# A change to a kernel

A Trainium2 kernel in raw Bass. Each change is traced through the code before it is run; then its result is given, and at the end why.

## The inputs

From the reference program:

~~~python
kernel_name = 'mk_prb_d1_jaxref_r8_51bd08'
~~~

The reference program's inputs, by name, type and shape:

~~~text
L0_attn_x: float32 [16, 256, 128]
L0_attn_W_q: float32 [128, 128]
L0_attn_W_k: float32 [128, 128]
L0_attn_W_v: float32 [128, 128]
L0_attn_W_o: float32 [128, 128]
L0_attn_gn_weight: float32 [128]
L0_attn_gn_bias: float32 [128]
L0_ffn_norm_w: float32 [128]
L0_ffn_w_macro: float32 [4, 128]
L0_ffn_w_micro: float32 [4, 2, 128]
L0_ffn_w1: float32 [8, 256, 128]
L0_ffn_w2: float32 [8, 128, 256]
~~~

## The kernel

This version passes the check below. Parts that the changes do not touch are left out, as marked.

~~~python
from contextlib import ExitStack
import concourse.bass as bass
from concourse import mybir
F32 = mybir.dt.float32
F32R = mybir.dt.float32r
ALU = mybir.AluOpType
ACT = mybir.ActivationFunctionType
AX_X = mybir.AxisListType.X
P = 128
B, T, D = 16, 256, 128
H = 16
DH = D // H
GH = 4
G = H // GH
TB = T // P
ITEM = 512
TI = ITEM // P
NI = B * T // ITEM
SLOTS = 2 * NI
E = 8
NG, PG = 4, 2
F = 256
FC = F // P
K = E * FC
LAG = 3
RING = 4
NR = NG + E
# ... lines 28 to 43 stand in the diff
GN_OPS = 10
def constants():
    import numpy as np
    c = np.zeros((P, NCONST), np.float32)
    def put(name, a):
        lo, hi = CONST[name]
        c[:, lo:hi] = np.asarray(a, np.float64).reshape(a.shape[0], -1)
# ... lines 51 to 60 left out
    put("kdecay", g ** -t)
    q = g ** t / np.sqrt(DH)
    mask = ((head % GH)[:, None, None] == np.arange(GH)[None, :, None]).astype(float)
    put("qdecay", mask * q[:, None, :])
# ... lines 65 to 71 stand in the diff
def wait(eng, sem, value):
    if isinstance(value, int) and value <= 0:
        return
    eng.wait_ge(sem, value)
def program(nc, x, w_q, w_k, w_v, w_o, gn_weight, gn_bias, norm_w, w_macro, w_micro, w1, w2, const, out):
    z_dram = nc.dram_tensor("z_rounds", (2 * NI * ITEM, D), F32, kind="Internal").ap()
    xa_dram = nc.dram_tensor("x_plus_attn", (B * T, D), F32, kind="Internal").ap()
    c_dram = nc.dram_tensor("combine", (SLOTS * E * TI, P), F32, kind="Internal").ap()
    x_rows = x.rearrange("b t d -> (b t) d")
    out_rows = out.rearrange("b t d -> (b t) d")
    def item_rows(rows, i):
        return rows[bass.ds(i * ITEM, ITEM), :].rearrange("(t p) d -> p t d", p=P)
    def batch_rows(rows, b):
        return rows[bass.ds(b * T, T), :].rearrange("(t p) d -> p t d", p=P)
    with ExitStack() as ctx:
        def sb(name, shape, dt=F32):
            return ctx.enter_context(nc.sbuf_tensor(name, shape, dt))
        def bank(name):
            return ctx.enter_context(nc.psum_tensor(name, [P, 512], F32))
        def sem(name):
            return ctx.enter_context(nc.semaphore(name))
        cst = sb("cst", [P, NCONST])
        def const_of(name):
            return cst[:, CONST[name][0]:CONST[name][1]]
        ident = const_of("ident")
        vecs = sb("vecs", [P, 3])
        norm_col, gnw_col, gnb_col = (vecs[:, n:n + 1] for n in range(3))
# ... lines 99 to 106 stand in the diff
        w2lo = sb("w2lo", [P, K, P], F32R)
        xall = sb("xall", [P, LNC, LNT, D])
        w1nat = sb("w1nat", [P, K, D])
        w2nat_sb = sb("w2nat", [P, E, F])
        w2nat = w2nat_sb[:]
        def w2nat_block(c):
            return w2nat_sb[:, c // FC, (c % FC) * P:(c % FC + 1) * P]
        stats = sb("stats", [P, LNC, LNT, 6])
        ln = sb("ln", [P, LNC, 6, LNT])
        zt = sb("zt", [P, TI, D])
        zn = sb("zn", [P, TI, D])
        ms = sb("ms", [P, 2, TI])
# ... lines 119 to 124 stand in the diff
        combine = sb("combine_tok", [P, NG, PG, TI])
        combine_T = sb("combine_T", [E * TI, P])
        cbc = sb("cbc", [P, 2, E, ITEM])
        hf = sb("hf", [P, RING, ITEM])
# ... lines 129 to 135 left out
        xt = sb("xt", [P, TB, D])
        xres = sb("xres", [P, TB, D])
# ... lines 138 to 141 left out
        vpad = sb("vpad", [P, TB, G, GH, GH, DH])
# ... lines 143 to 146 left out
        gst = sb("gst", [P, 6])
        gsq = sb("gsq", [P, 3])
        gmv = sb("gmv", [P, 2])
        ghm = sb("ghm", [P, 2])
        gv = sb("gv", [P, 4])
        ynT = sb("ynT", [P, T])
        xa_out = sb("xa_out", [P, TB, D])
# ... lines 154 to 159 stand in the diff
        s_rnat = sem("s_rnat")
        s_w1nat = sem("s_w1nat")
        s_w2nat = sem("s_w2nat")
        s_xall = [sem(f"s_xall{n}") for n in range(LNC)]
        s_zt = sem("s_zt")
        s_xt = sem("s_xt")
        s_xres = sem("s_xres")
# ... lines 167 to 169 left out
        s_z_stored = sem("s_z_stored")
        s_xa_stored = sem("s_xa_stored")
        s_c_stored = sem("s_c_stored")
        s_wtp = sem("s_wtp")
# ... lines 174 to 180 stand in the diff
        s_ms = sem("s_ms")
        s_rstd = sem("s_rstd")
        s_zn = sem("s_zn")
# ... lines 184 to 189 stand in the diff
        s_tanh = sem("s_tanh")
        s_cT = sem("s_cT")
        s_cT_sb = sem("s_cT_sb")
# ... lines 193 to 199 left out
        s_fin = sem("s_fin")
# ... lines 201 to 212 left out
        s_A = sem("s_A")
        s_av = sem("s_av")
        s_gn = sem("s_gn")
        s_gn_ps = sem("s_gn_ps")
        s_gn_mean = sem("s_gn_mean")
        s_gn_ms = sem("s_gn_ms")
        s_gn_pow = sem("s_gn_pow")
        s_yn = sem("s_yn")
        s_wo = sem("s_wo")
        s_wo_sb = sem("s_wo_sb")
        s_zero = sem("s_zero")
        def slots_of(eng, slot, pairs_alone=0):
# ... lines 225 to 233 left out
            slot(SLOTS - 1, 1, second=True, last=True)
        block = ctx.enter_context(nc.Block())
        @block.sync
        def _(sp):
# ... lines 238 to 258 stand in the diff
                rows = c_dram[bass.ds(j * (E * TI), E * TI), :]
                sp.dma_start(rows, combine_T[:]).then_inc(s_c_stored, 16)
                wait(sp, s_prod, prods)
                sp.wait_ge(s_c_stored, at(j, 16, 16))
# ... lines 263 to 269 stand in the diff
                    sp.wait_ge(s_xa_stored, (i - NI) * 32 + 32)
                    sp.dma_start(xa_in[:], item_rows(xa_dram, i - NI)).then_inc(s_xa_in, 16)
            def finish_store(i, second):
                if second:
                    sp.wait_ge(s_fin_out, at(i - NI, 1, 1))
                else:
# ... lines 276 to 298 stand in the diff
            sp.wait_ge(s_xa_stored, 16 * B)
# ... lines 300 to 324 stand in the diff
                wait(pe, s_cT_sb, at(j, 1, 0))
                for t in range(TI):
                    mm = pe.transpose(pp[:, t * P:(t + 1) * P], zn[:, t, :], ident)
# ... lines 328 to 339 stand in the diff
                pe.transpose(pp[0:E * TI, 0:P], combine[:].rearrange("p g k t -> p (g k t)"), ident)\
                    .then_inc(s_cT, 1)
            def expert_up(i, par, k):
                if k == 0:
                    pe.wait_ge(s_zlo, at(i, 1, 1))
                wait(pe, s_hhi, at(i, K, k - 1))
# ... lines 346 to 348 left out
                pe.matmul(o, w1hi[:, k, :], zlo[:, par, :], start=False, stop=True).then_inc(s_up, 1)
            def expert_down(i, k):
                e, first = k // FC, k % FC == 0
                pe.wait_ge(s_hlo, at(i, K, k + 1))
                if first:
                    wait(pe, s_prod, at(i, E, e - 1))
                o = down[e % 2][:, :]
                pe.matmul(o, w2hi[:, k, :], hhi[:, k % RING, :], start=first, stop=False)
                pe.matmul(o, w2lo[:, k, :], hhi[:, k % RING, :], start=False, stop=False)
                pe.matmul(o, w2hi[:, k, :], hlo[:, k % RING, :], start=False, stop=not first)\
# ... lines 359 to 377 stand in the diff
                for t in range(TB):
                    mm = pe.matmul(m0[:, t * T:(t + 1) * T], xT[:, t * P:(t + 1) * P],
                                   wT[:, 1:3, :].rearrange("p a n -> p (a n)"), start=True, stop=True)
                mm.then_inc(s_vk, 1)
            def ret_state(i):
                pe.wait_ge(s_k0, at(i, 1, 1))
                pe.wait_ge(s_v_sb, at(i, V_COPIES, V_COPIES))
                pe.wait_ge(s_qk_sb, at(i, QK_OPS, QK_OPS))
                pe.matmul(m1[:, 0:P], k0[:], v0[:], start=True, stop=True).then_inc(s_state, 1)
            def ret_score(i, t, g):
                o = (m0, m1)[g % 2]
                if t == 0 and g == 1:
                    pe.wait_ge(s_state_sb, at(i, 1, 1))
                n = t * G + g
                if n >= 2:
                    pe.wait_ge(s_A, at(i, TB * G, n - 1))
                rows = slice(32 * g, 32 * g + 32)
                pe.matmul(o[:, :], kT[rows, t * P:(t + 1) * P], qblk[rows, :, t * P:(t + 1) * P],
                          start=True, stop=True, tile_position=(32 * g, 0)).then_inc(s_score, 1)
            def ret_av(i, t):
# ... lines 398 to 404 stand in the diff
                    for g in range(G):
                        mm = pe.matmul(yy[32 * g:32 * g + 32, t * P:(t + 1) * P],
                                       vpad[:, t, g, h, :, :].rearrange("p a b -> p (a b)"),
                                       A[:, t, g, h, :], start=(t == 0 and h == 0), stop=(h == GH - 1),
                                       tile_position=(0, 32 * g), skip_group_check=True)
# ... lines 410 to 426 stand in the diff
                    if k >= LAG:
                        expert_down(i, k - LAG)
                    elif not first:
                        expert_down(i - 1, k - LAG + K)
                    if k == 0:
                        ret_transpose(i)
                    if k == 1:
                        ret_qk(i)
# ... lines 435 to 466 stand in the diff
            act.dma_start(rnat[0:NG, :], w_macro).then_inc(s_rnat, 16)
            act.dma_start(rnat[NG:NR, :], w_micro.rearrange("g e d -> (g e) d")).then_inc(s_rnat, 16)
            act.dma_start(vecs[:, 0:1], norm_w.rearrange("(p o) -> p o", o=1)).then_inc(s_vecs, 16)
            act.dma_start(vecs[:, 1:2], gn_weight.rearrange("(p o) -> p o", o=1)).then_inc(s_vecs, 16)
# ... lines 471 to 492 stand in the diff
                act.activation(rt[:, 7, :], rt[:, 3, :], ACT.Abs).then_inc(s_tanh, 1)
                act.wait_ge(s_tanh, at(j, 3, 2))
                act.activation(rt[:, 8, :], rt[:, 7, :], ACT.Tanh, scale=0.5).then_inc(s_tanh, 1)
            def prep_combine(j):
                act.wait_ge(s_cT, at(j, 1, 1))
                wait(act, s_c_stored, at(j, 16, 0))
                act.activation(combine_T[:], pp[0:E * TI, 0:P], ACT.Copy).then_inc(s_cT_sb, 1)
            def hidden(i, k):
                act.wait_ge(s_up, at(i, K, k + 1))
                wait(act, s_hlo, at(i, K, k + 1 - RING))
                act.activation(hf[:, k % RING, :], up[k % 2][:, :], ACT.Silu).then_inc(s_hf, 1)
                wait(act, s_down, at(i, K, k + 1 - RING))
                act.activation(hhi[:, k % RING, :], up[k % 2][:, :], ACT.Silu).then_inc(s_hhi, 1)
            def ret_xT(i):
                act.wait_ge(s_xT, at(i, 1, 1))
                wait(act, s_vk, at(i, 1, 0))
                act.activation(xT[:], m0[:, 0:T], ACT.Copy).then_inc(s_xT_sb, 1)
            def ret_v(i):
                act.wait_ge(s_vk, at(i, 1, 1))
                wait(act, s_av, at(i, TB, 0))
                for t in range(TB):
                    src = m0[:, t * T + P:(t + 1) * T].rearrange("p (g h d) -> p g h d", g=G, h=GH)
                    flat = vpad[:, t].rearrange("p g h a d -> p g (h a) d")[:, :, ::GH + 1, :]
                    act.activation(flat, src, ACT.Copy).then_inc(s_v_sb, 1)
                act.activation(v0[:], m0[:, P:T], ACT.Copy).then_inc(s_v_sb, 1)
            def ret_norm(i):
                act.wait_ge(s_gn, at(i, GN_OPS, GN_OPS))
# ... lines 520 to 529 stand in the diff
                    if k == 0:
# ... lines 531 to 589 stand in the diff
                dve.wait_ge(s_ms, at(j, 2, 1))
                dve.tensor_scalar(ms[:, 1, :], ms[:, 0, :], 1.0 / D, RMS_EPS, ALU.mult, ALU.add)\
                    .then_inc(s_ms, 1)
            def prep_low(j, par):
                dve.wait_ge(s_zhi, at(j, 1, 1))
                dve.scalar_tensor_tensor(out=zlo[:, par, :], in0=pp[:, :], scalar=norm_col,
                                         in1=zhi[:, par, :].bitcast(F32), op0=ALU.mult, op1=ALU.subtract)\
# ... lines 597 to 603 stand in the diff
                return rt[:, n, 0:TI]
            def wide(ap):
                return ap.unsqueeze(2).broadcast_to([P, TI, NG])
            def router(j, part):
                m = logit[:, :, 0:NG]
                u = logit[:, :, NG:NR].rearrange("p t (g k) -> p t g k", k=PG)
                def need(n):
                    dve.wait_ge(s_router, at(j, ROUTER_OPS, n))
                if part == 0:
                    dve.wait_ge(s_logit_sb, at(j, 1, 1))
# ... lines 614 to 690 left out
            def finish(i, second):
                dve.wait_ge(s_fin, at(i, 1, 1))
                dve.wait_ge(s_base, at(i, 16, 16))
                dve.wait_ge(s_z_stored, (i + LNC) * 16)
                flat = res[:].rearrange("p t d -> p (t d)")
                dve.tensor_tensor(flat, pp[:, :], base[:].rearrange("p t d -> p (t d)"), ALU.add)\
                    .then_inc(s_fin_sum, 1)
                if second:
                    dve.wait_ge(s_fin_sum, at(i, 1, 1))
                    dve.wait_ge(s_xa_in, at(i - NI, 16, 16))
                    dve.tensor_tensor(flat, flat, xa_in[:].rearrange("p t d -> p (t d)"), ALU.add)\
                        .then_inc(s_fin_out, 1)
# ... lines 703 to 708 left out
                dve.tensor_tensor(q1[:], m1[:, P:T], const_of("qdecay_plain"), ALU.mult).then_inc(s_qk_sb, 1)
                dve.tensor_tensor(kT[:], m1[:, T:2 * T], const_of("kdecay"), ALU.mult).then_inc(s_qk_sb, 1)
            def ret_k0(i):
                dve.wait_ge(s_v_sb, at(i, V_COPIES, V_COPIES))
                dve.tensor_tensor(k0[:], m0[:, 0:P], const_of("kdecay_tok"), ALU.mult).then_inc(s_k0, 1)
            def ret_state(i):
                dve.wait_ge(s_state, at(i, 1, 1))
                dve.tensor_tensor(state[:], m1[:, 0:P], const_of("headmask"), ALU.mult)\
                    .then_inc(s_state_sb, 1)
            def ret_mask(i, n):
                dve.wait_ge(s_score, at(i, TB * G, n + 1))
                t, g = n // G, n % G
                src = (m0, m1)[g % 2][:, :].rearrange("p (h q) -> p h q", h=GH)
                dve.tensor_tensor(A[:, t, g], src, const_of("causal").unsqueeze(1).broadcast_to([P, GH, P]),
                                  ALU.mult).then_inc(s_A, 1)
            def ret_stats(i):
                dve.wait_ge(s_av, at(i, TB, TB))
                dve.bn_stats(gst[:], yy[:, 0:T]).then_inc(s_gn, 1)
                dve.wait_ge(s_gn, at(i, GN_OPS, 1))
                me, ve, mo, vo = gst[:, 1:2], gst[:, 2:3], gst[:, 4:5], gst[:, 5:6]
                dve.tensor_scalar(ghm[:, 0:1], me, mo, 0.5, ALU.add, ALU.mult).then_inc(s_gn, 1)
                dve.tensor_tensor(gsq[:, 0:1], me, me, ALU.mult).then_inc(s_gn, 1)
                dve.tensor_scalar(gsq[:, 1:2], ve, vo, 1.0 / T, ALU.add, ALU.mult).then_inc(s_gn, 1)
                dve.wait_ge(s_gn, at(i, GN_OPS, 3))
                dve.scalar_tensor_tensor(out=gsq[:, 2:3], in0=mo, scalar=mo, in1=gsq[:, 0:1],
                                         op0=ALU.mult, op1=ALU.add).then_inc(s_gn, 1)
                dve.wait_ge(s_gn, at(i, GN_OPS, 5))
                dve.scalar_tensor_tensor(out=ghm[:, 1:2], in0=gsq[:, 2:3], scalar=0.5, in1=gsq[:, 1:2],
# ... lines 737 to 743 stand in the diff
                dve.scalar_tensor_tensor(out=gv[:, 1:2], in0=gmv[:, 1:2], scalar=LN_EPS, in1=gv[:, 0:1],
                                         op0=ALU.add, op1=ALU.subtract).then_inc(s_gn, 1)
            def ret_affine(i):
                dve.wait_ge(s_gn_pow, at(i, 1, 1))
                dve.tensor_tensor(gv[:, 2:3], gst[:, 0:1], gnw_col, ALU.mult).then_inc(s_gn, 1)
                dve.wait_ge(s_gn, at(i, GN_OPS, 9))
                dve.tensor_tensor(gst[:, 1:2], gmv[:, 0:1], gv[:, 2:3], ALU.mult).then_inc(s_gn_ms, 1)
                dve.wait_ge(s_gn_ms, at(i, 1, 1))
                dve.tensor_tensor(gv[:, 3:4], gnb_col, gst[:, 1:2], ALU.subtract).then_inc(s_gn, 1)
            def ret_residual(i):
# ... lines 754 to 766 stand in the diff
                    if k % 2 == 0:
                        if k >= 4:
# ... lines 769 to 823 stand in the diff
                if e > 1:
# ... lines 825 to 848 stand in the diff
        "L0_attn_gn_bias", "L0_ffn_norm_w", "L0_ffn_w_macro", "L0_ffn_w_micro", "L0_ffn_w1", "L0_ffn_w2"]
def kernel(**inputs):
# ... lines 851 to 866 left out
~~~

## The check

Each version is built for the chip and then run in the instruction-level simulator with its race detector on. The run must end, and the outputs must be finite and agree with the reference within bounds. A version can fail by a data race, a semaphore race, a deadlock, NaN or inf, wrong values, a read of memory that it has not written, or a refusal by the build. The simulator fills memory that was never written with NaN and refuses most reads of bytes that still belong to an earlier tile.

## Change 1, to the kernel above

~~~diff
--- before.py
+++ after.py
@@ -28,16 +28,19 @@
 LN_EPS = 1e-5
 RMS_EPS = 1e-6
 TOPK_EPS = 1e-9
-LNC = 4
+LNC = NI
 LNT = B * T // P // LNC
 CONST = {}
 _at = 0
-for _name, _w in (("ident", P), ("causal", P), ("headmask", P), ("headmean", P), ("kdecay_tok", P),
-                  ("kdecay", T), ("qdecay", GH * T), ("qdecay_plain", P),
-                  ("earlier", NG * NG), ("wins_needed", NG), ("minus_half", 64)):
+for _name, _w in (("ident", P), ("earlier", NG * NG), ("wins_needed", NG), ("minus_half", 8),
+                  ("qdecay", GH * T), ("kdecay", T), ("kdecay_tok", P), ("qdecay_plain", P),
+                  ("headmask", P), ("causal", P), ("headmean", P)):
     CONST[_name] = (_at, _at + _w)
     _at += _w
 NCONST = _at
+NFIRST = CONST["qdecay"][0]
+WGROUPS = 2 + 2 * K // 4
+LN_BEFORE = 3
 ROUTER_OPS = 24
 V_COPIES = 3
 QK_OPS = 3
@@ -65,7 +68,7 @@
     put("qdecay_plain", q[:, P:T])
     put("earlier", np.tile((np.arange(NG)[:, None] > np.arange(NG)[None, :]).astype(float)[None], (P, 1, 1)))
     put("wins_needed", np.tile(np.arange(NG)[None] - 1.0, (P, 1)))
-    put("minus_half", np.full((P, 64), -0.5))
+    put("minus_half", np.full((P, 8), -0.5))
     return c
 def at(i, per_slot, nth):
     return i * per_slot + nth
@@ -99,8 +102,8 @@
         wnat = sb("wnat", [P, 4, D])
         rnat = sb("rnat", [NR, D])
         wT = sb("wT", [P, 4, D])
-        rhi = sb("rhi", [P, NR], F32R)
-        rlo = sb("rlo", [P, NR], F32R)
+        rhi = sb("rhi", [P, P], F32R)
+        rlo = sb("rlo", [P, P], F32R)
         w1hi = sb("w1hi", [P, K, P], F32R)
         w1lo = sb("w1lo", [P, K, P], F32R)
         w2hi = sb("w2hi", [P, K, P], F32R)
@@ -119,6 +122,7 @@
         rstd = sb("rstd", [P, TI])
         zhi = sb("zhi", [P, 2, ITEM], F32R)
         zlo = sb("zlo", [P, 2, ITEM], F32R)
+        lgT = sb("lgT", [P, ITEM])
         logit = sb("logit", [P, TI, NR])
         rt = sb("rt", [P, 24, TI * NG])
         beats = sb("beats", [P, 3, TI, NG, NG])
@@ -154,6 +158,8 @@
         up = [bank(f"up{n}") for n in range(2)]
         down = [bank(f"down{n}") for n in range(2)]
         m0, m1, pp, yy = bank("m0"), bank("m1"), bank("pp"), bank("yy")
+        wbank = up + down
+        s_const0 = sem("s_const0")
         s_const = sem("s_const")
         s_vecs = sem("s_vecs")
         s_wnat = sem("s_wnat")
@@ -174,7 +180,7 @@
         s_whi = sem("s_whi")
         s_wlo = sem("s_wlo")
         s_ln = sem("s_ln")
-        s_ln_chain = sem("s_ln_chain")
+        s_ln_step = sem("s_ln_step")
         s_ln_var = sem("s_ln_var")
         s_ln_pow = sem("s_ln_pow")
         s_sq = sem("s_sq")
@@ -184,6 +190,8 @@
         s_zT = sem("s_zT")
         s_zhi = sem("s_zhi")
         s_zlo = sem("s_zlo")
+        s_lgT = sem("s_lgT")
+        s_lgT_sb = sem("s_lgT_sb")
         s_logit = sem("s_logit")
         s_logit_sb = sem("s_logit_sb")
         s_router = sem("s_router")
@@ -238,21 +246,21 @@
             x_pieces = x_rows.rearrange("(c t p) d -> c p t d", c=LNC, p=P)
             z_pieces = z_dram[0:B * T, :].rearrange("(c t p) d -> c p t d", c=LNC, p=P)
             sp.dma_start(xall[:, 0], x_pieces[0]).then_inc(s_xall[0], 16)
-            sp.dma_start(cst[:], const).then_inc(s_const, 16)
+            sp.dma_start(cst[:, 0:NFIRST], const[:, 0:NFIRST]).then_inc(s_const0, 16)
             for n, w in enumerate((w_q, w_k, w_v, w_o)):
                 sp.dma_start(wnat[:, n, :], w).then_inc(s_wnat, 16)
-            for n in range(1, LNC):
+            sp.dma_start(xall[:, 1], x_pieces[1]).then_inc(s_xall[1], 16)
+            sp.dma_start(cst[:, NFIRST:], const[:, NFIRST:]).then_inc(s_const, 16)
+            for n in range(2, LNC):
                 sp.dma_start(xall[:, n], x_pieces[n]).then_inc(s_xall[n], 16)
-            for n in range(LNC):
+            sp.dma_start(xres[:], batch_rows(x_rows, 0)).then_inc(s_xres, 16)
+            def store_piece(n):
                 sp.wait_ge(s_ln, n + 1)
                 sp.dma_start(z_pieces[n], xall[:, n]).then_inc(s_z_stored, 16)
-            sp.wait_ge(s_z_stored, 16 * LNC)
-            sp.dma_start(zt[:], item_rows(z_dram, 0)).then_inc(s_zt, 16)
-            sp.dma_start(xt[:], batch_rows(z_dram, 0)).then_inc(s_xt, 16)
-            sp.dma_start(xres[:], batch_rows(x_rows, 0)).then_inc(s_xres, 16)
-            def load_item(j, i_done):
-                wait(sp, s_zn, at(j, 1, 0))
-                wait(sp, s_z_stored, (i_done + LNC) * 16)
+            store_piece(0)
+            def load_item(j, stored):
+                sp.wait_ge(s_zn, at(j, 1, 0))
+                sp.wait_ge(s_z_stored, stored * 16)
                 sp.dma_start(zt[:], item_rows(z_dram, j)).then_inc(s_zt, 16)
             def spread(j, par, prods):
                 sp.wait_ge(s_cT_sb, at(j, 1, 1))
@@ -263,7 +271,8 @@
                 flat = rows.rearrange("(o r) p -> o (r p)", o=1).broadcast_to([P, E * ITEM])
                 sp.dma_start(cbc[:, par].rearrange("p e t -> p (e t)"), flat).then_inc(s_cbc, 16)
             spread(0, 0, 0)
-            load_item(1, 0)
+            for n in range(1, LN_BEFORE):
+                store_piece(n)
             def finish_loads(i, second):
                 sp.dma_start(base[:], item_rows(z_dram, i)).then_inc(s_base, 16)
                 if second:
@@ -276,23 +285,31 @@
                     sp.wait_ge(s_fin_sum, at(i, 1, 1))
                 dst = item_rows(out_rows, i - NI) if second else item_rows(z_dram, i + NI)
                 sp.dma_start(dst, res[:]).then_inc(s_z_stored, 16)
+            def store_retention(b):
+                sp.wait_ge(s_wo_sb, at(b, 1, 1))
+                sp.dma_start(batch_rows(xa_dram, b), xa_out[:]).then_inc(s_xa_stored, 16)
             def slot(i, par, first=False, second=False, last=False):
                 if not first:
                     finish_loads(i - 1, second)
                 if not last:
                     sp.wait_ge(s_xT, at(i, 1, 1))
+                    if first:
+                        sp.wait_ge(s_z_stored, 16)
                     sp.dma_start(xt[:], batch_rows(z_dram, i + 1)).then_inc(s_xt, 16)
-                    if not (isinstance(i, int) and i == SLOTS - 2):
-                        load_item(i + 2, 0 if first else i - 1)
                 if not first:
+                    store_retention(i - 1)
+                    sp.dma_start(xres[:], batch_rows(x_rows, i)).then_inc(s_xres, 16)
+                if not last and not (isinstance(i, int) and i == SLOTS - 2):
+                    load_item(i + 2, LN_BEFORE if first else LNC + i - 1)
+                if first:
+                    for n in range(LN_BEFORE, LNC):
+                        store_piece(n)
+                else:
                     finish_store(i - 1, second)
                 if not last:
                     spread(i + 1, 1 - par, at(i, E, 0))
-                sp.wait_ge(s_wo_sb, at(i, 1, 1))
-                sp.dma_start(batch_rows(xa_dram, i), xa_out[:]).then_inc(s_xa_stored, 16)
-                if not last:
-                    sp.dma_start(xres[:], batch_rows(x_rows, i + 1)).then_inc(s_xres, 16)
             slots_of(sp, slot, pairs_alone=1)
+            store_retention(B - 1)
             finish_loads(SLOTS - 1, True)
             finish_store(SLOTS - 1, True)
             sp.wait_ge(s_z_stored, 16 * (LNC + SLOTS))
@@ -300,25 +317,25 @@
             sp.wait_ge(s_c_stored, 16 * SLOTS)
         @block.tensor
         def _(pe):
-            pe.wait_ge(s_const, 16)
-            pe.wait_ge(s_wnat, 64)
-            for n in range(4):
-                mm = pe.transpose(up[0][:, n * P:(n + 1) * P], wnat[:, n, :], ident)
-            mm.then_inc(s_wtp, 1)
-            pe.wait_ge(s_rnat, 32)
-            pe.transpose(up[1][:, 0:NR], rnat[:, :], ident[0:NR, 0:NR]).then_inc(s_wtp, 1)
-            for grp in range(2 * K // 4):
-                if grp == 0:
-                    pe.wait_ge(s_w1nat, 16)
-                if grp == K // 4:
-                    pe.wait_ge(s_w2nat, 16)
-                pe.wait_ge(s_whi, grp + 1)
-                if grp >= 1:
-                    pe.wait_ge(s_wlo, grp)
-                for n in range(4):
-                    c = grp * 4 + n
-                    src = w1nat[:, c, :] if c < K else w2nat_block(c - K)
-                    mm = pe.transpose(up[grp % 2][:, n * P:(n + 1) * P], src, ident)
+            pe.wait_ge(s_const0, 16)
+            def weights(n):
+                o = wbank[n % 4]
+                if n >= 4:
+                    pe.wait_ge(s_whi, n - 3)
+                    wait(pe, s_wlo, n - 4)
+                if n == 0:
+                    pe.wait_ge(s_wnat, 64)
+                    for m in range(4):
+                        mm = pe.transpose(o[:, m * P:(m + 1) * P], wnat[:, m, :], ident)
+                elif n == 1:
+                    pe.wait_ge(s_rnat, 32)
+                    mm = pe.transpose(o[:, 0:NR], rnat[:, :], ident[0:NR, 0:NR])
+                else:
+                    pe.wait_ge(s_w1nat if n < 2 + K // 4 else s_w2nat, 16)
+                    for m in range(4):
+                        c = (n - 2) * 4 + m
+                        src = w1nat[:, c, :] if c < K else w2nat_block(c - K)
+                        mm = pe.transpose(o[:, m * P:(m + 1) * P], src, ident)
                 mm.then_inc(s_wtp, 1)
             def prep_transpose(j, par):
                 pe.wait_ge(s_zn, at(j, 1, 1))
@@ -328,12 +345,13 @@
                 mm.then_inc(s_zT, 1)
             def prep_logits(j, par):
                 pe.wait_ge(s_zlo, at(j, 1, 1))
+                pe.matmul(pp[:, :], rhi[:], zhi[:, par, :], start=True, stop=False)
+                pe.matmul(pp[:, :], rlo[:], zhi[:, par, :], start=False, stop=False)
+                pe.matmul(pp[:, :], rhi[:], zlo[:, par, :], start=False, stop=True).then_inc(s_lgT, 1)
+            def prep_logits_back(j):
+                pe.wait_ge(s_lgT_sb, at(j, 1, 1))
                 for t in range(TI):
-                    o = pp[:, t * NR:(t + 1) * NR]
-                    hi, lo = zhi[:, par, t * P:(t + 1) * P], zlo[:, par, t * P:(t + 1) * P]
-                    pe.matmul(o, hi, rhi[:], start=True, stop=False)
-                    pe.matmul(o, hi, rlo[:], start=False, stop=False)
-                    mm = pe.matmul(o, lo, rhi[:], start=False, stop=True)
+                    mm = pe.transpose(pp[:, t * P:(t + 1) * P], lgT[:, t * P:(t + 1) * P], ident)
                 mm.then_inc(s_logit, 1)
             def prep_combine(j):
                 pe.wait_ge(s_router, at(j, ROUTER_OPS, ROUTER_OPS))
@@ -359,19 +377,22 @@
                     .then_inc(s_down, 1)
             def finish(i, par):
                 pe.wait_ge(s_acc, at(i, E - 1, E - 1))
-                pe.wait_ge(s_logit_sb, at(i, 1, 1) if isinstance(i, int) and i == SLOTS - 1 else at(i, 1, 2))
+                pe.wait_ge(s_logit_sb, min(i + 3, SLOTS) if isinstance(i, int) else at(i, 1, 3))
                 for t in range(TI):
                     mm = pe.transpose(pp[:, t * P:(t + 1) * P], acc[:, par, t * P:(t + 1) * P], ident)
                 mm.then_inc(s_fin, 1)
             def ret_transpose(i):
-                pe.wait_ge(s_xt, at(i, 16, 16))
-                wait(pe, s_gn_mean, at(i, 1, 0))
+                if isinstance(i, int) and i == 0:
+                    pe.wait_ge(s_ln, 1)
+                else:
+                    pe.wait_ge(s_xt, at(i - 1, 16, 16))
+                wait(pe, s_A, at(i, TB * G, 0))
+                src = xall[:, 0] if isinstance(i, int) and i == 0 else xt
                 for t in range(TB):
-                    mm = pe.transpose(m0[:, t * P:(t + 1) * P], xt[:, t, :], ident)
+                    mm = pe.transpose(m0[:, t * P:(t + 1) * P], src[:, t, :], ident)
                 mm.then_inc(s_xT, 1)
             def ret_qk(i):
                 pe.wait_ge(s_xT_sb, at(i, 1, 1))
-                wait(pe, s_wo_sb, at(i, 1, 0))
                 pe.matmul(m1[:, 0:T], wT[:, 0, :], xT[:], start=True, stop=True)
                 pe.matmul(m1[:, T:2 * T], wT[:, 1, :], xT[:], start=True, stop=True).then_inc(s_qk, 1)
             def ret_vk(i):
@@ -398,7 +419,7 @@
                 pe.wait_ge(s_A, at(i, TB * G, (t + 1) * G))
                 o = yy[:, t * P:(t + 1) * P]
                 if t == 0:
-                    wait(pe, s_yn, at(i, 1, 0))
+                    wait(pe, s_wo_sb, at(i, 1, 0))
                 else:
                     pe.matmul(o, state[:], q1[:], start=True, stop=False, skip_group_check=True)
                 for h in range(GH):
@@ -410,17 +431,29 @@
                 mm.then_inc(s_av, 1)
             def ret_head_mean(i):
                 pe.wait_ge(s_gn, at(i, GN_OPS, 6))
-                pe.matmul(m0[:, 0:2], const_of("headmean"), ghm[:], start=True, stop=True)\
+                pe.matmul(yy[:, T:T + 2], const_of("headmean"), ghm[:], start=True, stop=True)\
                     .then_inc(s_gn_ps, 1)
             def ret_out(i):
                 pe.wait_ge(s_yn, at(i, 1, 1))
                 for t in range(TB):
-                    mm = pe.matmul(m1[:, t * P:(t + 1) * P], ynT[:, t * P:(t + 1) * P], wT[:, 3, :],
+                    mm = pe.matmul(yy[:, T + t * P:T + (t + 1) * P], ynT[:, t * P:(t + 1) * P], wT[:, 3, :],
                                    start=True, stop=True)
                 mm.then_inc(s_wo, 1)
+            for n in range(4):
+                weights(n)
             prep_transpose(0, 0)
+            weights(4)
+            weights(5)
             prep_logits(0, 0)
+            weights(6)
+            weights(7)
+            prep_logits_back(0)
+            weights(8)
+            weights(9)
             prep_combine(0)
+            pe.wait_ge(s_whi, WGROUPS)
+            pe.wait_ge(s_wlo, WGROUPS - 1)
+            pe.wait_ge(s_const, 16)
             def slot(i, par, first=False, second=False, last=False):
                 for k in range(K):
                     expert_up(i, par, k)
@@ -435,32 +468,33 @@
                     if k == 2:
                         ret_vk(i)
                     if k == 3:
-                        if not last:
+                        ret_state(i)
+                    if k == 4 and not first:
+                        ret_out(i - 1)
+                    if not last:
+                        if k == 4:
                             prep_transpose(i + 1, 1 - par)
-                        ret_state(i)
-                    if 4 <= k < 8:
-                        n = 2 * (k - 4)
-                        ret_score(i, n // G, n % G)
-                        ret_score(i, (n + 1) // G, (n + 1) % G)
-                    if k == 5 and not last:
-                        prep_logits(i + 1, 1 - par)
-                    if k == 7:
+                        if k == 6:
+                            prep_logits(i + 1, 1 - par)
+                        if k == 7:
+                            prep_logits_back(i + 1)
+                    if k == 9 and not first:
+                        finish(i - 1, 1 - par)
+                    if 5 <= k < 5 + TB * G:
+                        ret_score(i, (k - 5) // G, (k - 5) % G)
+                    if k == 10:
                         ret_av(i, 0)
-                    if k == 8 and not first:
-                        finish(i - 1, 1 - par)
-                    if k == 9:
+                    if k == 14:
                         ret_av(i, 1)
-                    if k == 12 and not last:
+                    if k == 13 and not last:
                         if not first:
                             pe.wait_ge(s_fin_sum, at(i, 1, 0))
                         prep_combine(i + 1)
-                    if k == 12:
-                        ret_head_mean(i)
-                    if k == 15:
-                        ret_out(i)
+                ret_head_mean(i)
             slots_of(pe, slot)
             for k in range(K - LAG, K):
                 expert_down(SLOTS - 1, k)
+            ret_out(B - 1)
             finish(SLOTS - 1, 1)
         @block.scalar
         def _(act):
@@ -471,22 +505,26 @@
             act.dma_start(vecs[:, 2:3], gn_bias.rearrange("(p o) -> p o", o=1)).then_inc(s_vecs, 16)
             act.dma_start(w1nat[:], w1.rearrange("e (c p) d -> p (e c) d", p=P)).then_inc(s_w1nat, 16)
             act.dma_start(w2nat, w2.rearrange("e d f -> d e f")).then_inc(s_w2nat, 16)
-            act.wait_ge(s_wtp, 1)
-            act.activation(wT[:].rearrange("p a n -> p (a n)"), up[0][:, :], ACT.Copy).then_inc(s_whi, 1)
-            for grp in range(1 + 2 * K // 4):
-                act.wait_ge(s_wtp, grp + 2)
-                if grp == 0:
-                    act.activation(rhi[:], up[1][:, 0:NR], ACT.Copy).then_inc(s_whi, 1)
-                    continue
-                c = (grp - 1) * 4
-                dst = w1hi[:, c:c + 4, :] if c < K else w2hi[:, c - K:c - K + 4, :]
-                act.activation(dst.rearrange("p a n -> p (a n)"), up[(grp - 1) % 2][:, :], ACT.Copy)\
-                    .then_inc(s_whi, 1)
-            act.wait_ge(s_vecs, 48)
+            def weights(n):
+                act.wait_ge(s_wtp, n + 1)
+                if n == 0:
+                    dst, src = wT[:].rearrange("p a n -> p (a n)"), wbank[0][:, :]
+                elif n == 1:
+                    act.wait_ge(s_zero, 2)
+                    dst, src = rhi[:, 0:NR], wbank[1][:, 0:NR]
+                else:
+                    c = (n - 2) * 4
+                    dst = (w1hi[:, c:c + 4, :] if c < K else w2hi[:, c - K:c - K + 4, :])\
+                        .rearrange("p a n -> p (a n)")
+                    src = wbank[n % 4][:, :]
+                act.activation(dst, src, ACT.Copy).then_inc(s_whi, 1)
             def prep_high(j, par):
                 act.wait_ge(s_zT, at(j, 1, 1))
                 wait(act, s_up, at(j, K, -K))
                 act.activation(zhi[:, par, :], pp[:, :], ACT.Copy, scale=norm_col).then_inc(s_zhi, 1)
+            def prep_logits(j):
+                act.wait_ge(s_lgT, at(j, 1, 1))
+                act.activation(lgT[:], pp[:, :], ACT.Copy).then_inc(s_lgT_sb, 1)
             def router_tanh(j):
                 act.wait_ge(s_router, at(j, ROUTER_OPS, 5))
                 act.activation(rt[:, 6, :], rt[:, 5, :], ACT.Tanh, scale=0.5).then_inc(s_tanh, 1)
@@ -520,10 +558,20 @@
                 wait(act, s_wo, at(i, 1, 0))
                 act.activation(ynT[:], yy[:, 0:T], ACT.Identity, scale=gv[:, 2:3], bias=gv[:, 3:4])\
                     .then_inc(s_yn, 1)
-            act.wait_ge(s_zero, 1)
+            for n in range(4):
+                weights(n)
+            act.wait_ge(s_vecs, 48)
             prep_high(0, 0)
+            weights(4)
+            weights(5)
+            prep_logits(0)
+            weights(6)
+            weights(7)
             router_tanh(0)
+            weights(8)
+            weights(9)
             prep_combine(0)
+            act.wait_ge(s_zero, 3)
             def slot(i, par, first=False, second=False, last=False):
                 for k in range(K):
                     hidden(i, k)
@@ -531,59 +579,60 @@
                         ret_xT(i)
                     if k == 2:
                         ret_v(i)
+                    if k == 1 and not first:
+                        ret_norm(i - 1)
                     if not last:
-                        if k == 3:
+                        if k == 4:
                             prep_high(i + 1, 1 - par)
                         if k == 6:
+                            prep_logits(i + 1)
+                        if k == 9:
                             router_tanh(i + 1)
-                        if k == 12:
+                        if k == 13:
                             prep_combine(i + 1)
-                    if k == 13:
-                        ret_norm(i)
             slots_of(act, slot)
+            ret_norm(B - 1)
         @block.vector
         def _(dve):
-            dve.memset(vpad[:].rearrange("p t g h a d -> p (t g h a d)"), 0.0).then_inc(s_zero, 1)
-            s_chain = s_ln_chain
-            done = [0]
-            def link(ins):
-                done[0] += 1
-                ins.then_inc(s_chain, 1)
-                return done[0]
-            for c in range(LNC):
+            ops = LNT + 6
+            def layernorm(c):
+                def need(n):
+                    dve.wait_ge(s_ln_step, at(c, ops, n))
                 dve.wait_ge(s_xall[c], 16)
                 for t in range(LNT):
-                    n = link(dve.bn_stats(stats[:, c, t, :], xall[:, c, t, :]))
-                dve.wait_ge(s_chain, n)
-                st = [stats[:, c, :, f] for f in range(6)]
-                mean2, diff, m2, sq, var, mean = (ln[:, c, f, :] for f in range(6))
-                link(dve.tensor_tensor(mean2, st[1], st[4], ALU.add))
-                link(dve.tensor_tensor(diff, st[1], st[4], ALU.subtract))
-                n = link(dve.tensor_tensor(m2, st[2], st[5], ALU.add))
-                dve.wait_ge(s_chain, n)
-                link(dve.tensor_scalar(mean, mean2, 0.5, None, ALU.mult))
-                link(dve.tensor_tensor(sq, diff, diff, ALU.mult))
-                n = link(dve.tensor_scalar(m2, m2, 1.0 / D, LN_EPS, ALU.mult, ALU.add))
-                dve.wait_ge(s_chain, n)
-                dve.scalar_tensor_tensor(out=var, in0=sq, scalar=0.25, in1=m2, op0=ALU.mult, op1=ALU.add)\
+                    dve.bn_stats(stats[:, c, t, :], xall[:, c, t, :]).then_inc(s_ln_step, 1)
+                me, ve, mo, vo = (stats[:, c, :, f] for f in (1, 2, 4, 5))
+                mean2, diff, v2, sq, var, mean = (ln[:, c, f, :] for f in range(6))
+                need(LNT)
+                dve.tensor_tensor(diff, me, mo, ALU.subtract).then_inc(s_ln_step, 1)
+                dve.tensor_tensor(v2, ve, vo, ALU.add).then_inc(s_ln_step, 1)
+                dve.tensor_tensor(mean2, me, mo, ALU.add).then_inc(s_ln_step, 1)
+                need(LNT + 2)
+                dve.tensor_tensor(sq, diff, diff, ALU.mult).then_inc(s_ln_step, 1)
+                dve.tensor_scalar(v2, v2, 1.0 / D, LN_EPS, ALU.mult, ALU.add).then_inc(s_ln_step, 1)
+                need(LNT + 5)
+                dve.scalar_tensor_tensor(out=var, in0=sq, scalar=0.25, in1=v2, op0=ALU.mult, op1=ALU.add)\
                     .then_inc(s_ln_var, 1)
-                xc = xall[:, c]
-                n = link(dve.tensor_tensor(xc, xc, mean.unsqueeze(2).broadcast_to([P, LNT, D]), ALU.subtract))
-                dve.wait_ge(s_chain, n)
+                dve.tensor_scalar(mean, mean2, 0.5, None, ALU.mult).then_inc(s_ln_step, 1)
+                need(LNT + 6)
                 dve.wait_ge(s_ln_pow, c + 1)
-                dve.tensor_tensor(xc, xc, mean2.unsqueeze(2).broadcast_to([P, LNT, D]), ALU.mult)\
-                    .then_inc(s_ln, 1)
-            dve.wait_ge(s_whi, 2)
-            dve.tensor_tensor(rlo[:], up[1][:, 0:NR], rhi[:].bitcast(F32), ALU.subtract).then_inc(s_wlo, 1)
-            for grp in range(2 * K // 4):
-                c = grp * 4
-                hi, lo = (w1hi, w1lo) if c < K else (w2hi, w2lo)
-                c %= K
-                dve.wait_ge(s_whi, grp + 3)
-                dve.tensor_tensor(lo[:, c:c + 4, :].rearrange("p a n -> p (a n)"), up[grp % 2][:, :],
-                                  hi[:, c:c + 4, :].bitcast(F32).rearrange("p a n -> p (a n)"),
-                                  ALU.subtract).then_inc(s_wlo, 1)
-            dve.wait_ge(s_vecs, 48)
+                for t in range(LNT):
+                    last = dve.tensor_scalar(xall[:, c, t, :], xall[:, c, t, :], ln[:, c, 5, t:t + 1],
+                                             ln[:, c, 0, t:t + 1], ALU.subtract, ALU.mult)
+                last.then_inc(s_ln, 1)
+            def weights(n):
+                dve.wait_ge(s_whi, n + 1)
+                c = (n - 2) * 4
+                if n == 1:
+                    dst, src, hi = rlo[:, 0:NR], wbank[1][:, 0:NR], rhi[:, 0:NR]
+                else:
+                    his, los = (w1hi, w1lo) if c < K else (w2hi, w2lo)
+                    dst, hi = (a[:, c % K:c % K + 4, :].rearrange("p a n -> p (a n)") for a in (los, his))
+                    src = wbank[n % 4][:, :]
+                dve.tensor_tensor(dst, src, hi.bitcast(F32), ALU.subtract).then_inc(s_wlo, 1)
+            dve.memset(rhi[:].bitcast(F32), 0.0).then_inc(s_zero, 1)
+            dve.memset(rlo[:].bitcast(F32), 0.0).then_inc(s_zero, 1)
+            dve.memset(vpad[:].rearrange("p t g h a d -> p (t g h a d)"), 0.0).then_inc(s_zero, 1)
             def prep_mean_square(j):
                 dve.wait_ge(s_sq, at(j, 1, 1))
                 dve.tensor_reduce(ms[:, 0, :], zn[:], AX_X, ALU.add).then_inc(s_ms, 1)
@@ -597,7 +646,8 @@
                     .then_inc(s_zlo, 1)
             def prep_logits(j):
                 dve.wait_ge(s_logit, at(j, 1, 1))
-                dve.tensor_copy(logit[:].rearrange("p t c -> p (t c)"), pp[:, 0:TI * NR]).then_inc(s_logit_sb, 1)
+                dve.tensor_copy(logit[:], pp[:, :].rearrange("p (t c) -> p t c", t=TI)[:, :, 0:NR])\
+                    .then_inc(s_logit_sb, 1)
             def row(n):
                 return rt[:, n, :].rearrange("p (t g) -> p t g", t=TI)
             def one(n):
@@ -737,7 +787,7 @@
                                          op0=ALU.mult, op1=ALU.add).then_inc(s_gn, 1)
             def ret_var(i):
                 dve.wait_ge(s_gn_ps, at(i, 1, 1))
-                dve.tensor_copy(gmv[:], m0[:, 0:2]).then_inc(s_gn_mean, 1)
+                dve.tensor_copy(gmv[:], yy[:, T:T + 2]).then_inc(s_gn_mean, 1)
                 dve.wait_ge(s_gn_mean, at(i, 1, 1))
                 dve.tensor_tensor(gv[:, 0:1], gmv[:, 0:1], gmv[:, 0:1], ALU.mult).then_inc(s_gn, 1)
                 dve.wait_ge(s_gn, at(i, GN_OPS, 7))
@@ -754,13 +804,29 @@
                 dve.wait_ge(s_wo, at(i, 1, 1))
                 dve.wait_ge(s_xres, at(i, 16, 16))
                 wait(dve, s_xa_stored, at(i, 16, 0))
-                dve.tensor_tensor(xa_out[:].rearrange("p t d -> p (t d)"), m1[:, 0:T],
+                dve.tensor_tensor(xa_out[:].rearrange("p t d -> p (t d)"), yy[:, T:2 * T],
                                   xres[:].rearrange("p t d -> p (t d)"), ALU.add).then_inc(s_wo_sb, 1)
+            layernorm(0)
             prep_mean_square(0)
+            dve.wait_ge(s_zero, 3)
+            for n in range(1, 4):
+                weights(n)
+            dve.wait_ge(s_vecs, 48)
             prep_low(0, 0)
+            weights(4)
+            weights(5)
+            layernorm(1)
             prep_logits(0)
-            for part in range(5):
-                router(0, part)
+            router(0, 0)
+            weights(6)
+            router(0, 1)
+            weights(7)
+            router(0, 2)
+            weights(8)
+            router(0, 3)
+            weights(9)
+            router(0, 4)
+            layernorm(2)
             def slot(i, par, first=False, second=False, last=False):
                 for k in range(K):
                     low(i, k)
@@ -769,55 +835,65 @@
                             weigh(i, par, (k - 4) // 2)
                         elif not first:
                             weigh(i - 1, 1 - par, E - 2 + k // 2)
-                    if k == 0 and not last:
+                    if k == 0 and not first:
+                        ret_var(i - 1)
+                    if k == 1 and not last:
                         prep_mean_square(i + 1)
                     if k == 1:
+                        if not first:
+                            ret_affine(i - 1)
                         ret_qk(i)
                     if k == 2:
                         ret_k0(i)
                     if k == 3:
+                        ret_state(i)
+                    if k == 4:
                         if not last:
                             prep_low(i + 1, 1 - par)
-                        ret_state(i)
-                    if 4 <= k < 8:
-                        ret_mask(i, 2 * (k - 4))
-                        ret_mask(i, 2 * (k - 4) + 1)
+                        if not first:
+                            ret_residual(i - 1)
+                    if 5 <= k < 5 + TB * G:
+                        ret_mask(i, k - 5)
                     if not last:
-                        if k == 5:
+                        if k == 7:
                             prep_logits(i + 1)
-                        if 6 <= k < 11:
-                            router(i + 1, k - 6)
-                    if k == 8 and not first:
+                        if 8 <= k < 13:
+                            router(i + 1, k - 8)
+                    if k == 9 and not first:
                         finish(i - 1, second)
-                    if k == 10:
-                        ret_stats(i)
-                    if k == 12:
-                        ret_var(i)
-                    if k == 13:
-                        ret_affine(i)
-                    if k == 15:
-                        ret_residual(i)
+                    if first and k >= 4 and k % 2 == 1 and LN_BEFORE + (k - 5) // 2 < LNC:
+                        layernorm(LN_BEFORE + (k - 5) // 2)
+                ret_stats(i)
             slots_of(dve, slot)
+            ret_var(B - 1)
+            ret_affine(B - 1)
             weigh(SLOTS - 1, 1, E - 2)
             weigh(SLOTS - 1, 1, E - 1)
+            ret_residual(B - 1)
             finish(SLOTS - 1, True)
         @block.gpsimd
         def _(pool):
             half = const_of("minus_half")
-            pool.wait_ge(s_const, 16)
-            for c in range(LNC):
+            pool.wait_ge(s_const0, 16)
+            def layernorm(c):
                 pool.wait_ge(s_ln_var, c + 1)
+                pool.wait_ge(s_ln_step, at(c, LNT + 6, LNT + 6))
                 pool.tensor_tensor(ln[:, c, 0, :], ln[:, c, 4, :], half[:, 0:LNT], ALU.pow)\
                     .then_inc(s_ln_pow, 1)
+            def source(j):
+                return xall[:, j] if isinstance(j, int) and j < 2 else zt
             def prep_square(j):
-                pool.wait_ge(s_zt, at(j, 16, 16))
+                if isinstance(j, int) and j < 2:
+                    pool.wait_ge(s_ln, j + 1)
+                else:
+                    pool.wait_ge(s_zt, at(j - 2, 16, 16))
                 wait(pool, s_zT, at(j, 1, 0))
-                pool.tensor_tensor(zn[:], zt[:], zt[:], ALU.mult).then_inc(s_sq, 1)
+                pool.tensor_tensor(zn[:], source(j)[:], source(j)[:], ALU.mult).then_inc(s_sq, 1)
             def prep_norm(j):
                 pool.wait_ge(s_ms, at(j, 2, 2))
                 pool.tensor_tensor(rstd[:], ms[:, 1, :], half[:, 0:TI], ALU.pow).then_inc(s_rstd, 1)
                 pool.wait_ge(s_rstd, at(j, 1, 1))
-                pool.tensor_tensor(zn[:], zt[:], rstd[:].unsqueeze(2).broadcast_to([P, TI, D]), ALU.mult)\
+                pool.tensor_tensor(zn[:], source(j)[:], rstd[:].unsqueeze(2).broadcast_to([P, TI, D]), ALU.mult)\
                     .then_inc(s_zn, 1)
             def add(i, par, e):
                 pool.wait_ge(s_prod, at(i, E, e + 1))
@@ -825,24 +901,30 @@
                     pool.wait_ge(s_acc, at(i, E - 1, e - 1))
                 pool.tensor_tensor(acc[:, par, :], acc[:, par, :], prod[:, e % 2, :], ALU.add)\
                     .then_inc(s_acc, 1)
+            layernorm(0)
             prep_square(0)
             prep_norm(0)
+            for c in range(1, LN_BEFORE):
+                layernorm(c)
+            def group_norm(b):
+                pool.wait_ge(s_gn, at(b, GN_OPS, 8))
+                pool.tensor_tensor(gst[:, 0:1], gv[:, 1:2], half[:, 0:1], ALU.pow).then_inc(s_gn_pow, 1)
             def slot(i, par, first=False, second=False, last=False):
                 if not last:
                     prep_square(i + 1)
                 if not first:
+                    group_norm(i - 1)
                     add(i - 1, 1 - par, E - 2)
                 if not last:
                     prep_norm(i + 1)
                 if not first:
                     add(i - 1, 1 - par, E - 1)
                 for e in range(1, E - 2):
-                    if e == E - 3:
-                        pool.wait_ge(s_gn, at(i, GN_OPS, 8))
-                        pool.tensor_tensor(gst[:, 0:1], gv[:, 1:2], half[:, 0:1], ALU.pow)\
-                            .then_inc(s_gn_pow, 1)
+                    if first:
+                        layernorm(LN_BEFORE + e - 1)
                     add(i, par, e)
             slots_of(pool, slot)
+            group_norm(B - 1)
             add(SLOTS - 1, 1, E - 2)
             add(SLOTS - 1, 1, E - 1)
 _INS = ["L0_attn_x", "L0_attn_W_q", "L0_attn_W_k", "L0_attn_W_v", "L0_attn_W_o", "L0_attn_gn_weight",
~~~

### Trace

1. The diff in order.
   - Constants: `LNC = NI` gives 8 pieces, with `LNT` = 32/8 = 4. The `CONST` order changes and `minus_half` shrinks to 8. `NFIRST`, `WGROUPS` (2+8 = 10) and `LN_BEFORE = 3` are new.
   - Buffers: `rhi`/`rlo` widen to 128 columns, `lgT` is new, and `wbank` names four PSUM banks.
   - Semaphores: `s_const0`, `s_ln_step`, `s_lgT` and `s_lgT_sb` are new.
   - SP: split constant load, `store_piece`, `load_item(j, stored)`, and `store_retention` delayed by one slot.
   - PE: four-bank `weights(n)`, transposed logits plus `prep_logits_back`, `ret_transpose(0)` from `xall`, head mean and output projection in `yy[:, T:2T]`, and a new slot order.
   - ACT, DVE and Pool: prologues interleaved, layernorms 3 to 7 inside slot 0, retention tail moved to the next slot.

2. Does the weights pipeline deadlock? PE `weights(n)` for n >= 4 waits `s_whi >= n-3` and `s_wlo >= n-4`. DVE starts at n = 1, so `s_wlo` equals n after group n. For n = 4: whi 1, wlo 0. For n = 5: whi 2, wlo 1, which is group 1 on the same bank. For n = 9: whi 6, wlo 5. The final waits are 10 and 9. ACT drains 0 to 3, then `prep_high(0)`, 4, 5, `prep_logits(0)`, matching PE. DVE does `prep_low` before 4 and 5, and PE needs `s_zlo` only after issuing 5. No cycle appears.

3. Layernorm counts: `ops` = 10. The increments are 4 stats, 3 sums, 2 products and 1 mean, which is 10. `need(6)` covers `diff` and `v2`; `need(9)` covers `sq` and the scaled `v2`. Pool overwrites `ln[:, c, 0]`, which is `mean2`, only after step 10, when `mean` has read it. The two pointer scalars of the final `tensor_scalar` are both fp32, so they share a dtype.

4. In slot 0 DVE runs pieces 3..7 at k = 5, 7, 9, 11, 13. Pool runs `layernorm(3 + e - 1)` for e = 1..5, each before `add(0, 0, e)`. Piece 4 on Pool follows `add(1)`, which needs `s_prod` 2 from `weigh(1)` at k = 6; DVE needs that power at k = 7. The same spacing holds to piece 7 at k = 13.

5. Logits: `rhi` as a [128,128] stationary operand gives `pp[r, token]`, with rows 12..127 zero from the memsets. ACT waits `s_zero >= 2` before `rhi[:, 0:NR]`. DVE waits 3 before `rlo`. `prep_logits_back` transposes each block, and the copy takes columns 0:12 of each. Values and shapes agree. The memset writes through `.bitcast(F32)` into an F32R tile; zero is exact, and the Trainium skill states no rule against it.

6. Could `pp` be overwritten early? The order per slot is transpose k = 4, logits 6, back 7, finish 9, combine 13. `finish(i-1)` waits `s_logit_sb` at (i-1)+3 = i+2, the copy for item i+1. In the last slots `min(i + 3, SLOTS)` gives 16. Combine waits `s_fin_sum >= i`. Each reader is covered.

7. `yy`: `ret_av(i,1)` completes, then DVE stats (`s_av`), head mean after `s_gn` 6, and `ret_var` through `s_gn_ps`. ACT reads after `s_gn` 10, PE `ret_out` follows `s_yn`, the residual follows `s_wo`, and `ret_av(i+1, 0)` waits `s_wo_sb`. No two engines meet in the bank. `m0`/`m1` are protected by `wait(pe, s_A, at(i, TB * G, 0))`; `A`, `state` and `q1` are protected by DVE's own wait on `s_av` in `ret_stats`.

8. Does the delayed tail block? In slot i, DVE does `weigh(i-1, 6)` and `ret_var(i-1)` at k = 0, Pool's `group_norm` follows, `ret_affine` is at k = 1, ACT `ret_norm` at k = 1, and PE `ret_out` at k = 4. ACT blocks at k = 1 only on DVE work that needs hidden chunk 1 at most. `router_tanh` at ACT k = 9 follows router part 0 at DVE k = 8. The middle router lines are left out, but part 0 still comes one step earlier. It runs on.

9. `zt` and `xt` counts: item 2 is the first `zt` load, matching `at(j - 2, 16, 16)`. Batch 1 is the first `xt` load, matching `at(i - 1, 16, 16)`. `xres` for batch i is reloaded only after `s_wo_sb` for i-1. For `xa_in`, item 7 needs 256 = 16 stores, and `store_retention(B - 1)` precedes it. Growth is about 2.7 KiB, which is small.

10. Now the SP waits on `s_z_stored`. SP issues `store_piece(0)` with +16, then `spread(0, 0, 0)`, then `store_piece(1)` and `store_piece(2)`, each another +16 on the same semaphore. None waits for the previous store to land: `store_piece` waits only `s_ln`, and `spread` waits `s_cT_sb`, `s_c_stored` and `s_prod`. Slot 0 then runs `sp.wait_ge(s_z_stored, 16)` and loads `batch_rows(z_dram, 1)`, rows 256..511, which store 0 wrote.

11. Can another store meet that 16? Up to 48 may be coming. Each DMA posts up to 16 separate engine increments, and the Trainium skill's DMA page says completion is not FIFO per issuing engine and that two in-flight DMAs on one semaphore can satisfy a partial count before the first has landed. So 16 can come from parts of stores 0, 1 and 2. Is there another chain from store 0's completion? No engine waits on `s_z_stored` before this line; DVE's first such wait is in slot 1. The `c_dram` round trip proves only its own completion. The question stays open as a real fault.

12. The other waits on it are full totals. `load_item(2, 3)` asks 48 with three issued, but comes after the `xt` load. Slot 1 asks 128 with eight issued, and slot i asks (8+i-1)*16, all that were issued. The loads of x take one semaphore per piece (`s_xall[n]`), which is how partial progress is told apart there; the z stores lack that.

13. Forecast: the arithmetic, bank use and blocking order look sound. The single weak point is `sp.wait_ge(s_z_stored, 16)` with three unordered stores on one semaphore, which a race detector should report as a wait met by different increments. The DRAM read behind it is the secondary form of the same fault. A pass is possible if the detector treats one queue's DMAs as completing in order.

Verdict before the run: it fails with a semaphore race (chance of passing: 33 in 100).

### Result

The version passed the check.

## Why change 1 passed

A near version failed with a data race:

~~~text
PsumBankConflict: PSUM bank conflict (core 0): DVE READ(pp) and the earlier PE WRITE(pp) both use PSUM bank 6, partitions 0-31, and nothing orders them: the earlier instruction is PE instruction #285 and engine DVE is only synchronized with PE instructions through #268.
Prior Instruction I-919 :  PE Matmult out=[dt.float32@pp_set+384:[[512, 128], [1, 128]]] in=[dt.float32@cst_set:[[2076, 128], [1, 128]], dt.float32@acc_set+384:[[1024, 128], [1, 128]]] start_tensor_calc=True stop_tensor_calc=True is_transpose=True tile_size=(128, 128) tile_position=(0, 0)  update:S[s_fin]++1
[cut]
~~~

From that version to this one:

~~~diff
--- before.py
+++ after.py
@@ -378,5 +378,5 @@
             def finish(i, par):
                 pe.wait_ge(s_acc, at(i, E - 1, E - 1))
-                pe.wait_ge(s_logit_sb, at(i, 1, 1) if isinstance(i, int) and i == SLOTS - 1 else at(i, 1, 2))
+                pe.wait_ge(s_logit_sb, min(i + 3, SLOTS) if isinstance(i, int) else at(i, 1, 3))
                 for t in range(TI):
                     mm = pe.transpose(pp[:, t * P:(t + 1) * P], acc[:, par, t * P:(t + 1) * P], ident)
~~~

The near version broke in PSUM bank `pp`. In a middle slot i, PE runs `prep_logits_back(i + 1)` at k = 7 and `finish(i - 1, 1 - par)` at k = 9. DVE's `prep_logits(i + 1)` copies `pp` at k = 7. That copy raises `s_logit_sb` to i + 2. `at(i, 1, 3)`, called with i - 1, waits for exactly that.

The near version waits only for i + 1, the previous slot's copy. Nothing else on PE by k = 9 proves the new copy: `ret_score` n = 3 needs `s_A` for two masks, made by k = 6; `expert_down` for chunk 6 needs `s_hlo` 7, also k = 6, and `s_prod` 2. So the transposes of `acc` may overwrite `pp` before DVE reads it. The message names that pair: DVE READ(pp) against PE instruction #285, which updates `s_fin`.

In the kernel before the change the same wait stood. There, `ret_score` n = 6 and 7 at k = 7 waited for masks issued after the copy at k = 5, so `s_A` ordered `finish` at k = 8.

The rule that different engines need an ordered use of one bank and quadrant comes from the message and from the PSUM page of the Trainium skill.

The trace in hindsight. Step 6 reached the decisive wait and closed it correctly, though it did not say what had ordered the copy before. Step 11 went wrong: it said the `c_dram` round trip "proves only its own completion". SP issues store 0, then the `combine_T` store, and waits `s_c_stored` before `store_piece(1)`. The combine store has E * TI = 32 rows on each side, so by the DMA page it likely uses k = 16 engines. That page says each increment lands only after every earlier write from its engine, across queues. Store 0's data and its increments have then landed before stores 1 and 2 are issued, and 16 has one meaning. Step 10's "None waits for the previous store to land" is therefore false between stores 0 and 1, and step 13 inherits the error when it speaks of "three unordered stores". The counts in step 12 stand: the z stores do share one semaphore, but at the wait for 16 that does no harm. The passing version does not have this fault on those rules. The simulator's pass alone settles nothing about the chip.

To carry over. When a schedule change moves a PSUM reader and the next writer of its bank, recount the writer's wait against that exact reader, because an unrelated semaphore may have been ordering them. Before calling a shared DMA semaphore ambiguous, check whether an intervening wait on a later DMA of the same queue over all 16 engines already drains the earlier one.
